# A change to a kernel

A Trainium2 kernel in raw Bass. Each change is traced through the code before it is run; then its result is given, and at the end why.

## The inputs

From the reference program:

~~~python
kernel_name = 'mk_audio_tower_d1_tok_audfeat4096_r4_644864'
~~~

The reference program's inputs, by name, type and shape:

~~~text
x: float32 [16, 64, 2048]
L0_tok_conv_in_w: float32 [128, 64, 7]
L0_tok_dw_w: float32 [128, 1, 5]
L0_tok_dw_b: float32 [128]
L0_tok_pw_w: float32 [128, 128, 1]
L0_tok_gn1_w: float32 [128]
L0_tok_gn1_b: float32 [128]
L0_tok_gn2_w: float32 [128]
L0_tok_gn2_b: float32 [128]
L0_attn_w_qa: float32 [1024, 384]
L0_attn_g_qa: float32 [384]
L0_attn_w_qb: float32 [384, 6144]
L0_attn_w_kva: float32 [1024, 192]
L0_attn_g_kva: float32 [128]
L0_attn_w_kvb: float32 [128, 8192]
L0_attn_w_o: float32 [4096, 1024]
L0_ffn_W_base: float32 [1024, 1024]
L0_ffn_b_base: float32 [1024]
L0_ffn_W_router: float32 [8, 1024]
L0_ffn_A: float32 [8, 16, 1024]
L0_ffn_B: float32 [8, 1024, 16]
~~~

## The kernel

This version passes the check below. Parts that the changes do not touch are left out, as marked.

~~~python
from contextlib import ExitStack
import concourse.bass as bass
from concourse import mybir
F32 = mybir.dt.float32
F16 = mybir.dt.float16
I32 = mybir.dt.int32
ALU = mybir.AluOpType
ACT = mybir.ActivationFunctionType
AX = mybir.AxisListType
B, CI, T, CH = 16, 64, 2048, 128
TAPS, PAD, DW_TAPS, DW_PAD = 7, 3, 5, 2
XW = T + 2 * PAD
PAIRS = (TAPS + 1) // 2
D = T // 2
P = 128
KT = D // P
QR, KVR, RD, NH = 384, 128, 64, 32
QT = QR // P
QK = RD + 128
TOK = B * CH
CHUNK = 512
HEADS = 4
GROUPS = NH // HEADS
QUAD = 4
QUADS = B // QUAD
ROUNDS = GROUPS * QUADS
RAW_Q, RAW_K, RAW_V, RAW_O, RAW_R = 0, QR, QR + P, QR + 2 * P, QR + 2 * P + D
# ... lines 28 to 37 left out
QC_S, KC_S = 2.0**6, 2.0**6
KR_S, QRO_S = 2.0**7, 2.0**7
WP_S, WR_S, M_S = 2.0**9, 2.0**8, 2.0**10
QP_S = QC_S * WP_S / 2.0**7
PR_S = 2.0**12
O_S = 2.0**8
# ... lines 44 to 60 left out
def wait_apart(eng, passed, *waits):
    for sem, value in waits:
        eng.wait_ge(sem, value)
    eng.sem_inc(passed, 1)
class Chain:
    def __init__(self, eng, sem, batch, per, passed=None):
        self.eng, self.sem, self.base, self.per, self.n = eng, sem, batch * per, per, 0
        self.passed = passed
    def __call__(self, ins, apart=True):
        self.n += 1
        assert self.n <= self.per
        ins.then_inc(self.sem, 1)
        if self.n < self.per and apart:
            if self.passed:
                wait_apart(self.eng, self.passed, (self.sem, self.base + self.n))
            else:
                self.eng.wait_ge(self.sem, self.base + self.n)
# ... lines 78 to 83 left out
def token_phase(nc, keep, raw_loaded, x_d, wc_d, wqk_d, pw_d, rows_d, params_d, consts_d, heads_d):
    AHEAD, MID, HID, PROJ, TAIL = -2, 1, 2, 3, 4
    LAST = B - 1
    with ExitStack() as ctx:
        def sb(name, shape, dt=F32):
            return ctx.enter_context(nc.sbuf_tensor(name, shape, dt))
        def pb(name):
            return ctx.enter_context(nc.psum_tensor(name, [P, CHUNK], F32))
        def sem(name):
            return ctx.enter_context(nc.semaphore(name))
        x_f = keep["wide0"]
        x_h = [keep["wide1"][:, :].bitcast(F16)[:, i * XW:(i + 1) * XW] for i in range(2)]
        x_l = [sb(f"x_l{i}", [P, XW], F16) for i in range(2)]
# ... lines 97 to 99 left out
        dw_h, dw_l = sb("dw_h", [P, D], F16), sb("dw_l", [P, D], F16)
        hid = sb("hid", [P, D])
        ht_h, ht_l = sb("ht_h", [P, D], F16), sb("ht_l", [P, D], F16)
        q_g, k_g, k_n = sb("q_g", [P, QR]), sb("k_g", [P, KVR]), sb("k_n", [P, KVR])
        diag = sb("diag", [P, P])
        kr_a, kr_b, kr2 = sb("kr_a", [P, RD]), sb("kr_b", [P, RD]), sb("kr2", [P, 2 * RD])
# ... lines 106 to 112 left out
        junk = sb("junk", [P, QR], F16)
        ss, rv, ry, rt, nrm, rinv = (sb(n, [P, 2]) for n in ("ss", "rv", "ry", "rt", "nrm", "rinv"))
        conv_ps = [pb("conv_ps0"), pb("conv_ps1")]
        stat_ps, turn_ps = pb("stat_ps"), pb("turn_ps")
        pw_ps = [pb("pw_ps0"), pb("pw_ps1")]
        q_ps, kv_ps = pb("q_ps"), pb("kv_ps")
        raw = {n: keep["resid"][:, (B - 6) * D + at:(B - 6) * D + at + width] for n, at, width in (
# ... lines 120 to 126 stand in the diff
         st1_ready, st2_ready, stat_done, s_copied, gn_step, gelu1_done, dw_step, dw_hi, dw_lo, pw_done,
         bn2_done, gelu2_done, bn3_step, ln_step, hid_done, ht_done, ht_hi, ht_lo, proj_done, ss_done,
         rms_step, rinv_done, q_taken, diag_done, kn_done, kr_step, tail1_done, tail2_done, t1_hi, t1_lo,
         kc_hi, kc_lo, t2_hi, t2_lo) = (sem(n) for n in (
             "pool_passed dve_passed zeroed zeroed_x x_loaded x_hi x_lo conv_done y1_copied bn1_done "
             "st1_ready st2_ready stat_done s_copied gn_step gelu1_done dw_step dw_hi dw_lo pw_done "
             "bn2_done gelu2_done bn3_step ln_step hid_done ht_done ht_hi ht_lo proj_done ss_done "
# ... lines 134 to 137 left out
        params, gains, resid = keep["params"], keep["gains"], keep["resid"]
        ident = keep["consts"][:, 0:P]
        cos, sin = keep["consts"][:, P:P + RD], keep["consts"][:, P + RD:P + 2 * RD]
# ... lines 141 to 148 left out
        def need(eng, sem, value, most):
            if isinstance(value, int):
# ... lines 151 to 153 left out
            eng.wait_ge(sem, value)
        @block.sync
        def _(sp):
            def load(b):
                sp.dma_start(x_f[0:CI, PAD:PAD + T], x_d[bass.ds(b, 1), :, :].rearrange("a c t -> (a c) t")
                             ).then_inc(x_loaded, 16)
                sp.dma_start(x_f[CI:P, PAD - 1:PAD - 1 + T],
                             x_d[bass.ds(b, 1), :, :].rearrange("a c t -> (a c) t")).then_inc(x_loaded, 16)
            sp.dma_start(raw["wc"], wc_d).then_inc(w_loaded["wc"], 16)
            sp.wait_ge(zeroed_x, 2)
            load(0)
            sp.dma_start(keep["params"][:, :], params_d).then_inc(w_loaded["params"], 16)
            sp.dma_start(raw["pw"], pw_d).then_inc(w_loaded["pw"], 16)
            sp.dma_start(raw["wqk"], wqk_d).then_inc(w_loaded["wqk"], 16)
            sp.dma_start(keep["consts"][:, :], consts_d).then_inc(w_loaded["consts"], 16)
            sp.dma_start(keep["gains"][:, :], rows_d.partition_broadcast(P)).then_inc(w_loaded["gains"], 16)
            with sp.Fori(1, B) as b:
                sp.wait_ge(x_hi, b)
                sp.wait_ge(x_lo, b)
                load(b)
            sp.wait_ge(x_hi, B)
            sp.wait_ge(x_lo, B)
            sp.dma_start(keep["wide0"][:, 0:RAW], heads_d[0, :, :]).then_inc(raw_loaded[0], 16)
            sp.wait_ge(conv_done, 4 * B)
            sp.dma_start(keep["wide1"][:, 0:RAW], heads_d[1, :, :]).then_inc(raw_loaded[1], 16)
        @block.scalar
        def _(act):
            scales = {"wc": CW_S, "pw": PW_S, "wqk": AW_S}
            def weights_high(n, at=slice(None)):
                act.wait_ge(w_loaded[n], 16)
                act.activation(keep[f"{n}_h"][:, at], raw[n][:, at], ACT.Copy, scale=scales[n]
                               ).then_inc(w_hi[n], 1)
            def x_high(b, p):
                act.wait_ge(x_loaded, b * 32 + 32)
                need(act, conv_done, b * 4 - 4, 4 * B)
                act.activation(x_h[p][:, :], x_f[:, :], ACT.Copy).then_inc(x_hi, 1)
            def copy_y1(i, p, c):
# ... lines 191 to 193 left out
                act.activation(y1[p][:, c * CHUNK:(c + 1) * CHUNK], conv_ps[c % 2][:, :], ACT.Copy
                               ).then_inc(y1_copied, 1)
                if isinstance(i, int) and i == 1:
                    weights_high("wqk", QUARTERS[c])
            def hidden_high(b, hf):
                act.wait_ge(ht_done, b * 2 + (hf + 1))
                if hf == 0:
                    need(act, proj_done, b, B)
                act.activation(ht_h[:, hf * CHUNK:(hf + 1) * CHUNK], turn_ps[:, :], ACT.Copy,
                               scale=LN_S).then_inc(ht_hi, 1)
# ... lines 204 to 212 stand in the diff
                    x_high(1, 1)
                if ok(PROJ):
                    hidden_high(i - PROJ, 0)
                if ok(0):
                    copy_y1(i, p, 1)
                if ok(PROJ):
# ... lines 219 to 226 left out
                if ok(HID):
                    b = i - HID
                    act.wait_ge(gn_step, i * GN_STEPS)
                    for hf in range(2):
                        act.activation(resid[:, bass.ds(b * D + hf * CHUNK, CHUNK)], pw_ps[hf][:, :],
                                       ACT.Gelu, bias=c12[:, 3:4], scale=c12[:, 2:3]).then_inc(gelu2_done, 1)
                if ok(TAIL):
                    b = i - TAIL
                    act.wait_ge(kn_done, b + 1)
                    act.activation(keep["kc_h"][:, bass.ds(b * P, P)], k_n[:, :], ACT.Copy, scale=KC_S
# ... lines 237 to 239 left out
                if ok(TAIL):
                    b = i - TAIL
                    act.wait_ge(tail1_done, b + 1)
                    act.activation(keep["qct_h"][:, :, bass.ds(b * P, P)],
                                   turn_ps[:, 0:QR].rearrange("p (k n) -> p k n", k=QT),
                                   ACT.Copy, scale=QC_S).then_inc(t1_hi, 1)
                    act.activation(keep["kct_h"][:, bass.ds(b * P, P)], turn_ps[:, QR:QR + P],
                                   ACT.Copy, scale=KC_S).then_inc(t1_hi, 1)
                if ok(MID):
# ... lines 249 to 251 left out
                    act.activation(dw_h[:, :], dw[:, :], ACT.Copy, scale=DW_S).then_inc(dw_hi, 1)
# ... lines 253 to 279 left out
        def _(pool):
# ... lines 281 to 284 left out
            pool.memset(keep["mean_mat"][:, :], 1.0 / P).then_inc(zeroed, 1)
# ... lines 286 to 288 left out
            def group_norms(i):
                waits = [(s_copied, i)]
                if not isinstance(i, int) or i >= 2:
                    waits.append((gelu1_done, i - MID if not isinstance(i, int) else min(i - MID, B)))
                if not isinstance(i, int) or i >= 3:
                    waits.append((gelu2_done, i * 2 - 2 * HID))
                wait_apart(pool, pool_passed, *waits)
# ... lines 296 to 306 left out
            def latent_scales(b):
                waits = [(ss_done, b * 2 + 2)]
                if not isinstance(b, int) or b >= 1:
                    waits.append((rinv_done, b))
                wait_apart(pool, pool_passed, *waits)
# ... lines 312 to 318 left out
            def layer_norm(b):
                waits = [(bn3_step, b * 3 + 3)]
                if not isinstance(b, int) or b >= 1:
                    waits.append((hid_done, b))
                wait_apart(pool, pool_passed, *waits)
# ... lines 324 to 341 left out
            pool.wait_ge(w_loaded["params"], 16)
            pipeline(pool, body, AHEAD, lags, TAIL)
        @block.vector
        def _(dve):
            dve.memset(x_f[:, 0:PAD], 0.0).then_inc(zeroed_x, 1)
            dve.memset(x_f[:, PAD - 1 + T:], 0.0).then_inc(zeroed_x, 1)
            def low(out, src, scale, high, done):
                dve.scalar_tensor_tensor(out=out, in0=src, scalar=scale, in1=high, op0=ALU.mult,
                                         op1=ALU.subtract).then_inc(done, 1)
# ... lines 351 to 353 left out
            def stats1(i, p, c):
                dve.wait_ge(y1_copied, i * 4 + (c + 1))
                dve.bn_stats(bn1[:, c, :], y1[p][:, c * CHUNK:(c + 1) * CHUNK]).then_inc(bn1_done, 1)
# ... lines 357 to 363 left out
            def tap(b, k):
                if k == 0:
                    dve.wait_ge(gelu1_done, b + 1)
                    need(dve, dw_lo, b, B)
                    dve.tensor_scalar(dw[:, :], g1[:, 0:2 * D:2], params[:, 0:1], params[:, 5:6],
                                      ALU.mult, ALU.add).then_inc(dw_step, 1)
                else:
                    dve.wait_ge(dw_step, b * DW_TAPS + k)
                    dve.scalar_tensor_tensor(out=dw[:, :], in0=g1[:, k:k + 2 * D - 1:2],
                                             scalar=params[:, k:k + 1], in1=dw[:, :],
                                             op0=ALU.mult, op1=ALU.add).then_inc(dw_step, 1)
# ... lines 375 to 378 left out
            def take_latents(b):
# ... lines 380 to 387 left out
                dve.tensor_tensor(kr_a[:, :], kv_ps[:, KVR:KVR + RD], cos, ALU.mult).then_inc(kr_step, 1)
# ... lines 389 to 398 left out
            def latent_norms(b):
# ... lines 400 to 406 left out
                dve.tensor_scalar(diag[:, :], ident, rinv[:, 0:1], None, ALU.mult).then_inc(diag_done, 1)
                dve.tensor_scalar(k_n[:, :], k_g[:, :], rinv[:, 1:2], None, ALU.mult).then_inc(kn_done, 1)
            def body(i, p, ok):
# ... lines 410 to 414 left out
                if isinstance(i, int) and i == 2:
                    for n in ("consts", "gains"):
                        dve.wait_ge(w_loaded[n], 16)
# ... lines 418 to 449 left out
                if ok(HID):
# ... lines 451 to 455 left out
                    waits = [(bn3_step, b * 3 + 2)]
                    if not isinstance(b, int) or b >= 1:
                        waits.append((ln_step, b * LN_STEPS))
                    wait_apart(dve, dve_passed, *waits)
# ... lines 460 to 463 left out
                if ok(0):
                    stats1(i, p, 3)
                    waits = [(bn1_done, i * 4 + 4)]
                    if not isinstance(i, int) or i >= 1:
                        waits.append((stat_done, i))
                    wait_apart(dve, dve_passed, *waits)
# ... lines 470 to 493 left out
            dve.wait_ge(w_loaded["params"], 16)
            pipeline(dve, body, -1, lags, TAIL)
        @block.tensor
        def _(pe):
# ... lines 498 to 543 left out
            def body(i, p, ok):
# ... lines 545 to 547 left out
                if isinstance(i, int) and i == 3:
                    pe.wait_ge(w_lo["wqk"], 4)
                    pe.wait_ge(w_loaded["consts"], 16)
# ... lines 551 to 570 left out
                if ok(TAIL):
# ... lines 572 to 578 left out
                    pe.transpose(turn_ps[:, QR:QR + P], k_n[:, :], ident).then_inc(tail1_done, 1)
                if ok(PROJ):
                    project(i - PROJ, 1)
                if ok(TAIL):
# ... lines 583 to 585 left out
                    pe.transpose(turn_ps[:, 0:P], kr2[:, :], ident).then_inc(tail2_done, 1)
# ... lines 587 to 596 left out
class Round:
    def __init__(self, eng, t, parity=None):
        self.eng, self.t, self.known, self.kept = eng, t, isinstance(t, int), {}
        self.parity = t % 2 if self.known else parity
    def held(self, name, value, most):
        if name not in self.kept:
            self.kept[name] = fresh(self.eng, value, most)
        return self.kept[name]
    @property
    def slot(self):
        return self.held("slot", self.t * QUAD, ROUNDS * QUAD)
    @property
    def group(self):
        return self.held("group", self.t // QUADS, GROUPS)
    @property
    def side(self):
        return self.held("side", (self.t // QUADS) % 2, 1)
    @property
    def tok(self):
        return self.held("tok", (self.t % QUADS) * (QUAD * P), TOK - QUAD * P)
    @property
    def half(self):
        if self.parity is not None:
            return self.parity * (HEADS * CHUNK)
        return self.held("half", (self.t % 2) * (HEADS * CHUNK), HEADS * CHUNK)
    @property
    def place(self):
        return self.held("place", self.t % HEADS, HEADS - 1)
def attention_phase(nc, keep, raw_loaded, heads_d):
    with ExitStack() as ctx:
        def sb(name, shape, dt=F32):
            return ctx.enter_context(nc.sbuf_tensor(name, shape, dt))
        def pb(name, dt=F32):
            return ctx.enter_context(nc.psum_tensor(name, [P, CHUNK], dt))
        def sem(name):
            return ctx.enter_context(nc.semaphore(name))
        raws = [keep["wide0"], keep["wide1"]]
        wp_h, wp_l = sb("wp_h", [P, 2, QT, HEADS, P], F16), sb("wp_l", [P, 2, QT, HEADS, P], F16)
# ... lines 635 to 657 stand in the diff
        EXP_SCALE = QK ** -0.5 / (QP_S * KC_S)
        block = ctx.enter_context(nc.Block())
        def rounds(eng, start, body):
            def run(t, more, parity=None):
                def at(k):
                    if isinstance(t, int) and not 0 <= t + k < ROUNDS:
                        return None
                    return Round(eng, t + k if k else t, parity if k == 0 or parity is None else 1 - parity)
                body(at(-1), at(0), at(1), more)
            start()
            run(0, True)
            with eng.Fori(1, ROUNDS - HEADS - 2, 2) as t:
                run(t, True, 1)
                run(t + 1, True, 0)
            run(ROUNDS - HEADS - 1, True)
            with eng.Fori(ROUNDS - HEADS, ROUNDS - 1) as t:
                run(t, False)
# ... lines 675 to 686 stand in the diff
                act.activation(out, src, ACT.Copy, scale=scale).then_inc(done, 1)
            def prod_high(h, p, sd, k, part, bank, fresh):
                act.wait_ge(prod_done, h * 3 + part + 1)
                if part == 0:
                    high(wp_h[:, bass.ds(sd, 1), :, bass.ds(k, 1), :].rearrange("p a t k n -> p (a t) (k n)"),
                         bank[:, 0:QR].rearrange("p (t n) -> p t n", t=QT), WP_S, prod_hi)
                    if not fresh:
                        act.wait_ge(rope_done, h * 4 - 15)
                    high(wr_h[:, bass.ds(sd, 1), :, bass.ds(k * RD, RD)].rearrange("p a t n -> p (a t) n"),
                         raws[p][:, RAW_R:RAW].rearrange("p (t n) -> p t n", t=QT), WR_S, wr_hi)
                else:
                    if not fresh:
                        act.wait_ge(out_done, h * 8 - 31)
                    high(m_h[:, bass.ds((sd * HEADS + k) * D + (part - 1) * CHUNK, CHUNK)], bank[:, :],
                         M_S, prod_hi)
            def query_high(r, j, bank=qp_ps):
                act.wait_ge(qp_done, r.slot + (j + 1))
                if not r.known or r.t >= 2:
                    act.wait_ge(s_done, r.slot - 4)
                high(qp_h[:, bass.ds(r.half + j * CHUNK, CHUNK)], bank[:, :],
                     QP_S / (QC_S * WP_S), qp_hi)
            def rope_high(s):
# ... lines 709 to 715 stand in the diff
            def start():
                for h in range(HEADS):
                    for part in range(3):
                        prod_high(h, h % 2, 0, h, part, start_banks[(3 * h + part) % 4], True)
# ... lines 720 to 727 stand in the diff
                    act.wait_ge(wr_lo, now.t + HEADS)
                    load(now.t + HEADS + 1, 1 - now.parity)
                for j in range(QUAD):
# ... lines 731 to 755 stand in the diff
            def low(out, src, scale, high, done):
                dve.scalar_tensor_tensor(out=out, in0=src, scalar=scale, in1=high, op0=ALU.mult,
                                         op1=ALU.subtract).then_inc(done, 1)
            def prod_low(h, p, sd, k, part, bank):
                dve.wait_ge(prod_hi, h * 3 + part + 1)
                if part == 0:
                    at = (slice(None), bass.ds(sd, 1), slice(None), bass.ds(k, 1), slice(None))
                    low(wp_l[at].rearrange("p a t k n -> p (a t) (k n)"),
                        bank[:, 0:QR].rearrange("p (t n) -> p t n", t=QT), WP_S,
                        wp_h[at].rearrange("p a t k n -> p (a t) (k n)"), prod_lo)
                    dve.wait_ge(wr_hi, h + 1)
                    at = (slice(None), bass.ds(sd, 1), slice(None), bass.ds(k * RD, RD))
                    low(wr_l[at].rearrange("p a t n -> p (a t) n"),
                        raws[p][:, RAW_R:RAW].rearrange("p (t n) -> p t n", t=QT), WR_S,
                        wr_h[at].rearrange("p a t n -> p (a t) n"), wr_lo)
                else:
                    at = bass.ds((sd * HEADS + k) * D + (part - 1) * CHUNK, CHUNK)
                    low(m_l[:, at], bank[:, :], M_S, m_h[:, at], prod_lo)
            def query_low(r, j, bank=qp_ps):
                dve.wait_ge(qp_hi, r.slot + (j + 1))
                at = bass.ds(r.half + j * CHUNK, CHUNK)
                low(qp_l[:, at], bank[:, :], QP_S / (QC_S * WP_S), qp_h[:, at], qp_lo)
# ... lines 778 to 783 stand in the diff
                dve.tensor_tensor(rb[:, :, 0:HR], x[:, :, HR:RD],
                                  sin[:, None, 0:HR].broadcast_to([P, HEADS, HR]), ALU.mult
                                  ).then_inc(rot_step, 1)
                dve.tensor_tensor(rb[:, :, HR:RD], x[:, :, 0:HR],
# ... lines 788 to 799 stand in the diff
                dve.scalar_tensor_tensor(out=resid[:, at], in0=out_ps[hf][:, :], scalar=1.0 / (O_S * M_S),
                                         in1=resid[:, at], op0=ALU.mult, op1=ALU.add).then_inc(out_added, 1)
            def start():
# ... lines 803 to 809 stand in the diff
                for j in range(QUAD):
                    s = now.slot + j
                    dve.wait_ge(s_done, s + 1)
                    dve.tensor_reduce(mx[:, :], s_ps[:, :].rearrange("p (h n) -> p h n", h=HEADS), AX.X,
                                      ALU.max).then_inc(max_step, 1)
                    dve.wait_ge(max_step, s * 2 + 1)
                    if before or j:
                        dve.wait_ge(exp_done, s * 4)
                    dve.tensor_scalar(nmx[:, :], mx[:, :], -EXP_SCALE, None, ALU.mult).then_inc(max_step, 1)
                    if after or j < QUAD - 1:
                        rotate(s + 1)
                    dve.wait_ge(exp_done, s * 4 + 4)
                    dve.reciprocal(rrec[:, :], rsum[:, :]).then_inc(norm_step, 1)
                    dve.wait_ge(norm_step, s * 2 + 1)
                    dve.tensor_tensor(prob[:, :, :], prob[:, :, :],
                                      rrec[:, :, None].broadcast_to([P, HEADS, P]), ALU.mult
                                      ).then_inc(norm_step, 1)
# ... lines 827 to 845 stand in the diff
                    dve.wait_ge(out_added, ROUNDS * 8)
            rounds(dve, start, body)
        @block.tensor
        def _(pe):
            def products(h, p, part, bank, free):
                raw = raws[p]
                if part == 0:
                    pe.wait_ge(raw_loaded[p], (h - p) * 8 + 16)
                if not isinstance(free, int) or free > 0:
# ... lines 855 to 859 left out
                else:
                    at = RAW_O + (part - 1) * CHUNK
                    last = pe.matmul(bank[:, :], raw[:, RAW_V:RAW_V + P], raw[:, at:at + CHUNK],
                                     start=True, stop=True)
                last.then_inc(prod_done, 1)
            def queries(r, j, bank=qp_ps, free=0):
                pe.wait_ge(prod_lo, r.group * (3 * HEADS) + (3 * j + 1))
                if not r.known or r.t or j > free:
                    pe.wait_ge(qp_lo, r.slot + (j - free))
                side, tok = fresh(pe, r.side, 1), fresh(pe, r.tok, TOK - QUAD * P)
                n = 0
                for w, q in ((wp_h, qct_h), (wp_l, qct_h), (wp_h, qct_l)):
                    for k in range(QT):
                        last = pe.matmul(bank[:, :],
                                         w[:, bass.ds(side, 1), k, j, :].rearrange("p a n -> p (a n)"),
                                         q[:, k, bass.ds(tok, CHUNK)], start=n == 0, stop=n == 3 * QT - 1)
                        n += 1
                last.then_inc(qp_done, 1)
            def rope(r, j):
                if j == 0:
                    pe.wait_ge(wr_lo, r.group * HEADS + HEADS)
                if not r.known or r.t or j:
                    pe.wait_ge(rot_step, r.slot * 4 + (4 * j - 1))
                side, tok = fresh(pe, r.side, 1), fresh(pe, r.tok, TOK - QUAD * P)
# ... lines 884 to 901 left out
            def scores(r, j, operands):
# ... lines 903 to 905 left out
                if not r.known or r.t or j:
                    pe.wait_ge(exp_done, r.slot * 4 + 4 * j)
                out = [s_ps[:, h * P:(h + 1) * P] for h in range(HEADS)]
# ... lines 909 to 912 left out
                pe.wait_ge(zt_turned, r.slot * 16 + (16 * j + 16))
                for h in range(HEADS):
                    pe.matmul(out[h], zt[:, h, :], rope_h, start=False, stop=False)
                    last = pe.matmul(out[h], zt[:, h, :], rope_l, start=False, stop=h == HEADS - 1)
                last.then_inc(s_done, 1)
            def outputs(r, j):
                pe.wait_ge(o_lo, r.slot + (j + 1))
                if j == 0:
                    pe.wait_ge(prod_lo, r.group * (3 * HEADS) + 3 * HEADS)
                side = fresh(pe, r.side, 1)
                for hf in range(2):
                    if not r.known or r.t or j:
                        pe.wait_ge(out_added, r.slot * 2 + (j * 2 + hf - 1))
                    for h in range(HEADS):
                        at = bass.ds(side * (HEADS * D) + (h * D + hf * CHUNK), CHUNK)
                        pe.matmul(out_ps[hf][:, :], ot_h[:, h, :], m_h[:, at], start=h == 0, stop=False)
                        pe.matmul(out_ps[hf][:, :], ot_h[:, h, :], m_l[:, at], start=False, stop=False)
                        last = pe.matmul(out_ps[hf][:, :], ot_l[:, h, :], m_h[:, at], start=False,
                                         stop=h == HEADS - 1)
                    last.then_inc(out_done, 1)
            def start():
# ... lines 934 to 940 stand in the diff
                for j in range(QUAD):
                    s = now.slot + j
                    scores(now, j, operands)
                    if after or j < QUAD - 1:
                        if j < QUAD - 1:
                            rope(now, j + 1)
                        else:
                            rope(after, 0)
                    if before or j:
                        if j:
# ... lines 951 to 973 stand in the diff
def ffn_phase(nc, keep, wb_d, ha_d, lb_d, bias_d, out_d):
    with ExitStack() as ctx:
        def sb(name, shape, dt=F32):
            return ctx.enter_context(nc.sbuf_tensor(name, shape, dt))
        def pb(name):
            return ctx.enter_context(nc.psum_tensor(name, [P, CHUNK], F32))
        def sem(name):
            return ctx.enter_context(nc.semaphore(name))
        stage = sb("stage", [P, KT, D])
        raw_ha, raw_lb = sb("raw_ha", [P, KT * HA]), sb("raw_lb", [P, D])
        wb_h, wb_l = sb("wb_h", [P, KT, D], F16), sb("wb_l", [P, KT, D], F16)
        ha_h, ha_l = sb("ha_h", [P, KT, HA], F16), sb("ha_l", [P, KT, HA], F16)
        lb_h, lb_l = sb("lb_h", [P, D], F16), sb("lb_l", [P, D], F16)
        bias = sb("bias", [P, D])
        hid = sb("hid2", [P, D])
        ht_h = [sb(f"fht_h{i}", [P, D], F16) for i in range(2)]
        ht_l = [sb(f"fht_l{i}", [P, D], F16) for i in range(2)]
# ... lines 991 to 1000 left out
        hwt_h, hwt_l = sb("hwt_h", [P, P], F16), sb("hwt_l", [P, P], F16)
        turn_ps = [pb("fturn0"), pb("fturn1")]
        ha_ps, hwt_ps = pb("ha_ps"), pb("hwt_ps")
        out_ps = [[pb(f"fout{i}{j}") for j in range(2)] for i in range(2)]
        (pool_passed, dve_passed, filled, powered, ln_step, coef, hid_done, biased, ht_done, ht_hi, ht_lo, ha_done, route_step, ex_done, hw_done,
         hwt_done, hwt_hi, hwt_lo, out_done, result_done, split_hi, split_lo, small_hi, small_lo) = (
            sem(n) for n in (
                "fpool_passed fdve_passed filled fpowered fln_step fcoef fhid_done biased fht_done fht_hi fht_lo ha_done route_step ex_done "
                "hw_done hwt_done hwt_hi hwt_lo fout_done result_done split_hi split_lo small_hi small_lo").split())
        stage_loaded = [sem(f"stage_loaded{k}") for k in range(KT)]
        small_loaded = [sem(f"small_loaded{i}") for i in range(3)]
        stored = [sem(f"stored{i}") for i in range(2)]
# ... lines 1013 to 1015 left out
        resid, ident = keep["resid"], keep["consts"][:, 0:P]
# ... lines 1017 to 1019 left out
        def _(sp):
            sp.dma_start(raw_ha[:, :], ha_d).then_inc(small_loaded[0], 16)
            for k in range(KT):
                sp.dma_start(stage[:, k, :], wb_d[:, k, :]).then_inc(stage_loaded[k], 16)
                if k == 3:
                    sp.dma_start(bias[:, :], bias_d.partition_broadcast(P)).then_inc(small_loaded[2], 16)
            sp.dma_start(raw_lb[:, :], lb_d).then_inc(small_loaded[1], 16)
            def store(b, p):
                sp.wait_ge(result_done, b * 2 + 2)
# ... lines 1029 to 1033 left out
            for p in range(2):
                sp.wait_ge(stored[p], B // 2 * 16)
        @block.scalar
        def _(act):
# ... lines 1038 to 1040 left out
            def split_weights(tiles):
                for k in tiles:
                    act.wait_ge(stage_loaded[k], 16)
                    act.activation(wb_h[:, k, :], stage[:, k, :], ACT.Copy, scale=AW_S).then_inc(split_hi, 1)
            def body(i, p, ok):
# ... lines 1046 to 1055 left out
                if ok(0):
# ... lines 1057 to 1059 left out
                    act.activation(hwt_h[:, :], hwt_ps[:, 0:P], ACT.Copy, scale=HW_S * UN).then_inc(hwt_hi, 1)
                if ok(-1):
                    for hf in range(2):
                        act.wait_ge(ht_done, i * 2 + hf + 3)
                        act.activation(ht_h[1 - p][:, hf * CHUNK:(hf + 1) * CHUNK], turn_ps[hf][:, :],
                                       ACT.Copy, scale=LN_S).then_inc(ht_hi, 1)
                if isinstance(i, int) and i == -1:
                    split_weights(range(EARLY, KT))
                    act.wait_ge(small_loaded[1], 16)
                    act.activation(lb_h[:, :], raw_lb[:, :], ACT.Copy, scale=LB_S).then_inc(small_hi, 1)
# ... lines 1070 to 1072 left out
        def _(pool):
            def body(i, p, ok):
                later = not isinstance(i, int)
                if ok(0):
# ... lines 1077 to 1085 left out
                    at = bass.ds(i * D, D)
                    pool.tensor_tensor(resid[:, at], resid[:, at], bias[:, :], ALU.add).then_inc(biased, 1)
# ... lines 1088 to 1091 left out
        def _(dve):
            def low(out, src, scale, high, done):
                dve.scalar_tensor_tensor(out=out, in0=src, scalar=scale, in1=high, op0=ALU.mult,
                                         op1=ALU.subtract).then_inc(done, 1)
# ... lines 1096 to 1101 left out
            def body(i, p, ok):
# ... lines 1103 to 1149 left out
                if ok(0):
# ... lines 1151 to 1153 left out
                    for hf in range(2):
                        dve.wait_ge(out_done, i * 2 + hf + 1)
                        dve.scalar_tensor_tensor(out=result[p][:, hf * CHUNK:(hf + 1) * CHUNK],
                                                 in0=out_ps[p][hf][:, :], scalar=UN,
                                                 in1=resid[:, bass.ds(i * D + hf * CHUNK, CHUNK)],
                                                 op0=ALU.mult, op1=ALU.add).then_inc(result_done, 1)
# ... lines 1160 to 1164 left out
        def _(pe):
            def body(i, p, ok):
                later = not isinstance(i, int)
                if ok(0):
# ... lines 1169 to 1191 left out
                    pe.transpose(hwt_ps[:, 0:P], hw[:, :, :].rearrange("p e r -> p (e r)"), ident
                                 ).then_inc(hwt_done, 1)
                    base(1, range(KT // 2, KT))
                if ok(-1):
                    pe.wait_ge(hid_done, i + 2)
                    for hf in range(2):
                        if later or i >= 0:
                            pe.wait_ge(ht_lo, i * 2 + hf + 1)
                        for k in range(4):
                            last = pe.transpose(turn_ps[hf][:, k * P:(k + 1) * P],
                                                hid[:, (4 * hf + k) * P:(4 * hf + k + 1) * P], ident)
                        last.then_inc(ht_done, 1)
                if ok(0):
# ... lines 1205 to 1207 left out
                    for hf in range(2):
                        sl = slice(hf * CHUNK, (hf + 1) * CHUNK)
                        pe.matmul(out_ps[p][hf][:, :], hwt_h[:, :], lb_h[:, sl], start=False, stop=False)
                        pe.matmul(out_ps[p][hf][:, :], hwt_h[:, :], lb_l[:, sl], start=False, stop=False)
                        pe.matmul(out_ps[p][hf][:, :], hwt_l[:, :], lb_h[:, sl], start=False, stop=True
                                  ).then_inc(out_done, 1)
            pe.wait_ge(small_lo, 1)
            pipeline(pe, body, -1, [-1, 0], 2)
def build(nc, x_d, wc_d, pw_d, wqk_d, rows_d, params_d, consts_d, heads_d, wb_d, ha_d, lb_d, bias_d, out_d):
    nc.disable_value_cache = True
    with ExitStack() as whole:
# ... lines 1219 to 1225 stand in the diff
            keep.update(make(first_two, [(f"wide{i}", (P, XW), F32) for i in range(2)]))
            raw_loaded = [first_two.enter_context(nc.semaphore(f"raw_loaded{i}")) for i in range(2)]
            with ExitStack() as first:
                keep.update(make(first, [
                    ("params", (P, 10), F32), ("gains", (P, QR + KVR), F32),
                    ("wc_h", (P, PAIRS * CH), F16), ("wc_l", (P, PAIRS * CH), F16),
                    ("pw_h", (P, CH), F16), ("pw_l", (P, CH), F16),
                    ("wqk_h", (P, KT * (QR + KVR + RD)), F16), ("wqk_l", (P, KT * (QR + KVR + RD)), F16)]))
# ... lines 1234 to 1238 left out
def rotary_tables(np):
    inv_freq = 1.0 / np.float32(10000.0) ** (np.arange(0, RD, 2, dtype=np.float32) / np.float32(RD))
# ... lines 1241 to 1243 left out
def kernel(**inputs):
# ... lines 1245 to 1251 left out
    wqk = wqk.reshape(KT, P, QR + KVR + RD).transpose(1, 0, 2).reshape(P, -1)
# ... lines 1253 to 1272 left out
    args = [nc.dram_tensor(n, v.shape, mybir.dt.from_np(v.dtype), kind="ExternalInput").ap()
            for n, v in arrays.items()]
    args.append(nc.dram_tensor("tower_out", (B, CH, D), F32, kind="ExternalOutput").ap())
# ... lines 1276 to 1278 left out
~~~

## The check

Each version is built for the chip and then run in the instruction-level simulator with its race detector on. The run must end, and the outputs must be finite and agree with the reference within bounds. A version can fail by a data race, a semaphore race, a deadlock, NaN or inf, wrong values, a read of memory that it has not written, or a refusal by the build. The simulator fills memory that was never written with NaN and refuses most reads of bytes that still belong to an earlier tile.

## Change 1, to the kernel above

~~~diff
--- before.py
+++ after.py
@@ -120,7 +120,6 @@
             ("wc", 0, PAIRS * CH), ("pw", PAIRS * CH, CH), ("wqk", PAIRS * CH + CH, KT * (QR + KVR + RD)))}
         w_loaded = {n: sem(f"{n}_loaded") for n in ("wc", "pw", "wqk", "consts", "params", "gains")}
         w_hi, w_lo = {n: sem(f"{n}_hi") for n in raw}, {n: sem(f"{n}_lo") for n in raw}
-        ident_done = sem("ident_done")
         quarter = KT * (QR + KVR + RD) // 4
         QUARTERS = [slice(k * quarter, (k + 1) * quarter) for k in range(4)]
         (pool_passed, dve_passed, zeroed, zeroed_x, x_loaded, x_hi, x_lo, conv_done, y1_copied, bn1_done,
@@ -204,9 +203,6 @@
             def body(i, p, ok):
                 if isinstance(i, int) and i == 0:
                     weights_high("pw")
-                if isinstance(i, int) and i == 2:
-                    act.wait_ge(w_loaded["consts"], 16)
-                    act.activation(keep["ident_h"][:, :], ident, ACT.Copy).then_inc(ident_done, 1)
                 if ok(0):
                     copy_y1(i, p, 0)
                 if isinstance(i, int) and i == 0:
@@ -635,23 +631,24 @@
         wr_h, wr_l = sb("wr_h", [P, 2, QT, HEADS * RD], F16), sb("wr_l", [P, 2, QT, HEADS * RD], F16)
         m_h, m_l = sb("m_h", [P, 2 * HEADS * D], F16), sb("m_l", [P, 2 * HEADS * D], F16)
         qp_h, qp_l = sb("qp_h", [P, 2 * HEADS * CHUNK], F16), sb("qp_l", [P, 2 * HEADS * CHUNK], F16)
-        ra, rb, rz = (sb(n, [P, HEADS, RD]) for n in ("ra", "rb", "rz"))
+        ra, rb = (sb(n, [P, HEADS, RD]) for n in ("ra", "rb"))
         z = sb("z", [P, HEADS, 2 * RD], F16)
         zt = sb("zt", [P, HEADS, P], F16)
         prob = sb("prob", [P, HEADS, P])
-        pt_h, pt_l = sb("pt_h", [P, CHUNK], F16), sb("pt_l", [P, CHUNK], F16)
+        p_h, p_l = sb("p_h", [P, CHUNK], F16), sb("p_l", [P, CHUNK], F16)
+        pt_h, pt_l = sb("pt_h", [P, HEADS, P], F16), sb("pt_l", [P, HEADS, P], F16)
         ot_h, ot_l = sb("ot_h", [P, HEADS, P], F16), sb("ot_l", [P, HEADS, P], F16)
         mx, nmx, rsum, rrec = (sb(n, [P, HEADS]) for n in ("mx", "nmx", "rsum", "rrec"))
         qp_ps, prod_ps, rope_ps = pb("qp_ps"), pb("prod_ps"), pb("rope_ps")
-        s_ps, pt_ps, out_ps = pb("s_ps"), pb("pt_ps"), [pb("out_ps0"), pb("out_ps1")]
+        s_ps, av_ps, out_ps = pb("s_ps"), pb("av_ps"), [pb("out_ps0"), pb("out_ps1")]
         start_banks = [prod_ps, s_ps, *out_ps]
         (prod_done, prod_hi, prod_lo, wr_hi, wr_lo, qp_done, qp_hi, qp_lo, rope_done, rot_step,
-         z_hi, z_lo, zt_turned, sp_passed, s_done, max_step, exp_done, norm_step, pt_done, pt_hi, pt_lo,
+         z_hi, z_lo, zt_turned, sp_passed, act_passed, s_done, max_step, exp_done, norm_step, p_hi, p_lo, hi_turned, lo_turned,
          av_done, o_hi, o_lo, out_done, out_added) = (sem(n) for n in (
              "prod_done prod_hi prod_lo wr_hi wr_lo qp_done qp_hi qp_lo rope_done rot_step "
-             "z_hi z_lo zt_turned sp_passed s_done max_step exp_done norm_step pt_done pt_hi pt_lo "
+             "z_hi z_lo zt_turned sp_passed act_passed s_done max_step exp_done norm_step p_hi p_lo hi_turned lo_turned "
              "av_done o_hi o_lo out_done out_added").split())
-        resid, ident, ident_h = keep["resid"], keep["consts"][:, 0:P], keep["ident_h"]
+        resid = keep["resid"]
         cos, sin = keep["consts"][:, P:P + RD], keep["consts"][:, P + RD:P + 2 * RD]
         qct_h, qct_l, kct_h, kct_l = keep["qct_h"], keep["qct_l"], keep["kct_h"], keep["kct_l"]
         kc_h, kc_l, kr_h, kr_l = keep["kc_h"], keep["kc_l"], keep["kr_h"], keep["kr_l"]
@@ -675,12 +672,14 @@
             run(ROUNDS - 1, False)
         @block.sync
         def _(sp):
-            sp.wait_ge(z_lo, 1)
-            sp.dma_start_transpose(zt[:, :, :], z[:, :, :].rearrange("p h n -> p (h n)")).then_inc(zt_turned, 16)
+            def turn(s):
+                wait_apart(sp, sp_passed, (p_hi, s + 1), *([] if isinstance(s, int) else [(av_done, s)]))
+                sp.dma_start_transpose(pt_h[:, :, :], p_h[:, :]).then_inc(hi_turned, 16)
+                wait_apart(sp, sp_passed, (p_lo, s + 1))
+                sp.dma_start_transpose(pt_l[:, :, :], p_l[:, :]).then_inc(lo_turned, 16)
+            turn(0)
             with sp.Fori(1, ROUNDS * QUAD) as s:
-                wait_apart(sp, sp_passed, (z_lo, s + 1), (s_done, s))
-                sp.dma_start_transpose(zt[:, :, :], z[:, :, :].rearrange("p h n -> p (h n)")
-                                       ).then_inc(zt_turned, 16)
+                turn(s)
         @block.scalar
         def _(act):
             def high(out, src, scale, done):
@@ -709,7 +708,14 @@
                 act.wait_ge(rot_step, s * 4 + 4)
                 if not isinstance(s, int) or s >= 1:
                     act.wait_ge(zt_turned, s * 16)
-                high(z[:, :, 0:RD], rz[:, :, :], QRO_S / (QC_S * WR_S), z_hi)
+                high(z[:, :, 0:RD], ra[:, :, :], QRO_S / (QC_S * WR_S), z_hi)
+            def turn_rope(s):
+                waits = [(z_lo, s + 1)]
+                if not isinstance(s, int) or s >= 1:
+                    waits.append((s_done, s))
+                wait_apart(act, act_passed, *waits)
+                act.dma_start_transpose(zt[:, :, :], z[:, :, :].rearrange("p h n -> p (h n)")
+                                        ).then_inc(zt_turned, 16)
             def load(h, p):
                 act.dma_start(raws[p][:, 0:RAW], heads_d[bass.ds(h, 1), :, :].rearrange("a p n -> (a p) n")
                               ).then_inc(raw_loaded[p], 16)
@@ -720,8 +726,9 @@
                     if h < HEADS - 1:
                         act.wait_ge(wr_lo, h + 1)
                         load(h + 2, h % 2)
-                    query_high(Round(act, 0), h, (qp_ps, pt_ps)[h % 2])
+                    query_high(Round(act, 0), h, (qp_ps, av_ps)[h % 2])
                 rope_high(0)
+                turn_rope(0)
             def body(before, now, after, more):
                 if more and (not now.known or now.t + HEADS + 1 < NH):
                     act.wait_ge(prod_done, now.t * 3 + 3 * HEADS)
@@ -731,25 +738,27 @@
                     s = now.slot + j
                     act.wait_ge(max_step, s * 2 + 2)
                     if before or j:
-                        act.wait_ge(pt_done, s)
+                        act.wait_ge(p_lo, s)
                     for h in range(HEADS):
                         act.activation(prob[:, h, :], s_ps[:, h * P:(h + 1) * P], ACT.Exp,
                                        bias=nmx[:, h:h + 1], scale=EXP_SCALE,
                                        accum_out=rsum[:, h:h + 1]).then_inc(exp_done, 1)
                     if after or j < QUAD - 1:
                         rope_high(s + 1)
-                    act.wait_ge(pt_done, s + 1)
+                    act.wait_ge(norm_step, s * 2 + 2)
                     if before or j:
-                        act.wait_ge(av_done, s)
-                    high(pt_h[:, :], pt_ps[:, :], PR_S, pt_hi)
+                        act.wait_ge(hi_turned, s * 16)
+                    high(p_h[:, :], prob[:, :, :].rearrange("p h n -> p (h n)"), PR_S, p_hi)
+                    if after or j < QUAD - 1:
+                        turn_rope(s + 1)
                     if after:
                         query_high(after, j)
+                    if more and j:
+                        prod_high(now.t + HEADS, now.parity, now.side * -1 + 1, now.place, j - 1, prod_ps, False)
                     act.wait_ge(av_done, s + 1)
                     if before or j:
                         act.wait_ge(out_done, s * 2)
-                    high(ot_h[:, :, :].rearrange("p h n -> p (h n)"), pt_ps[:, :], O_S / (PR_S * KC_S), o_hi)
-                    if more and j:
-                        prod_high(now.t + HEADS, now.parity, now.side * -1 + 1, now.place, j - 1, prod_ps, False)
+                    high(ot_h[:, :, :].rearrange("p h n -> p (h n)"), av_ps[:, :], O_S / (PR_S * KC_S), o_hi)
             rounds(act, start, body)
         @block.vector
         def _(dve):
@@ -778,6 +787,8 @@
             HR = RD // 2
             def rotate(s):
                 dve.wait_ge(rope_done, s + 1)
+                if not isinstance(s, int) or s >= 1:
+                    dve.wait_ge(z_lo, s)
                 x = rope_ps[:, 0:HEADS * RD].rearrange("p (h n) -> p h n", h=HEADS)
                 dve.tensor_tensor(ra[:, :, :], x, cos[:, None, :].broadcast_to([P, HEADS, RD]), ALU.mult
                                   ).then_inc(rot_step, 1)
@@ -788,12 +799,10 @@
                                   sin[:, None, HR:RD].broadcast_to([P, HEADS, HR]), ALU.mult
                                   ).then_inc(rot_step, 1)
                 dve.wait_ge(rot_step, s * 4 + 3)
-                if not isinstance(s, int) or s >= 1:
-                    dve.wait_ge(z_hi, s)
-                dve.tensor_tensor(rz[:, :, :], ra[:, :, :], rb[:, :, :], ALU.add).then_inc(rot_step, 1)
+                dve.tensor_tensor(ra[:, :, :], ra[:, :, :], rb[:, :, :], ALU.add).then_inc(rot_step, 1)
             def rope_low(s):
                 dve.wait_ge(z_hi, s + 1)
-                low(z[:, :, RD:2 * RD], rz[:, :, :], QRO_S / (QC_S * WR_S), z[:, :, 0:RD], z_lo)
+                low(z[:, :, RD:2 * RD], ra[:, :, :], QRO_S / (QC_S * WR_S), z[:, :, 0:RD], z_lo)
             def add_out(r, j, hf):
                 dve.wait_ge(out_done, r.slot * 2 + (j * 2 + hf + 1))
                 at = bass.ds(r.tok * (D // P) + (j * D + hf * CHUNK), CHUNK)
@@ -803,7 +812,7 @@
                 for h in range(HEADS):
                     for part in range(3):
                         prod_low(h, h % 2, 0, h, part, start_banks[(3 * h + part) % 4])
-                    query_low(Round(dve, 0), h, (qp_ps, pt_ps)[h % 2])
+                    query_low(Round(dve, 0), h, (qp_ps, av_ps)[h % 2])
                 rotate(0)
                 rope_low(0)
             def body(before, now, after, more):
@@ -827,19 +836,21 @@
                     behind = (now, j - 1) if j else (before, QUAD - 1)
                     if behind[0]:
                         add_out(*behind, 0)
+                    dve.wait_ge(p_hi, s + 1)
+                    if before or j:
+                        dve.wait_ge(lo_turned, s * 16)
+                    low(p_l[:, :], prob[:, :, :].rearrange("p h n -> p (h n)"), PR_S, p_h[:, :], p_lo)
                     if after or j < QUAD - 1:
                         rope_low(s + 1)
                     if behind[0]:
                         add_out(*behind, 1)
-                    dve.wait_ge(pt_hi, s + 1)
-                    low(pt_l[:, :], pt_ps[:, :], PR_S, pt_h[:, :], pt_lo)
                     if after:
                         query_low(after, j)
-                    dve.wait_ge(o_hi, s + 1)
-                    low(ot_l[:, :, :].rearrange("p h n -> p (h n)"), pt_ps[:, :], O_S / (PR_S * KC_S),
-                        ot_h[:, :, :].rearrange("p h n -> p (h n)"), o_lo)
                     if more and j:
                         prod_low(now.t + HEADS, now.parity, now.side * -1 + 1, now.place, j - 1, prod_ps)
+                    dve.wait_ge(o_hi, s + 1)
+                    low(ot_l[:, :, :].rearrange("p h n -> p (h n)"), av_ps[:, :], O_S / (PR_S * KC_S),
+                        ot_h[:, :, :].rearrange("p h n -> p (h n)"), o_lo)
                 if not after:
                     for hf in range(2):
                         add_out(now, QUAD - 1, hf)
@@ -934,7 +945,7 @@
                 for h in range(HEADS):
                     for part in range(3):
                         products(h, h % 2, part, start_banks[(3 * h + part) % 4], 3 * h + part - 3)
-                    queries(Round(pe, 0), h, (qp_ps, pt_ps)[h % 2], 1)
+                    queries(Round(pe, 0), h, (qp_ps, av_ps)[h % 2], 1)
                 rope(Round(pe, 0), 0)
             def body(before, now, after, more):
                 operands = score_operands(now, 0)
@@ -951,23 +962,21 @@
                             outputs(now, j - 1)
                         else:
                             outputs(before, QUAD - 1)
-                    pe.wait_ge(norm_step, s * 2 + 2)
-                    if before or j:
-                        pe.wait_ge(o_lo, s)
-                    for h in range(HEADS):
-                        turned = pe.transpose(pt_ps[:, h * P:(h + 1) * P], prob[:, h, :], ident)
-                    turned.then_inc(pt_done, 1)
                     if after:
                         queries(after, j)
                     if j < QUAD - 1:
                         operands = score_operands(now, j + 1)
-                    pe.wait_ge(pt_lo, s + 1)
-                    at = bass.ds(now.tok + j * P, P)
-                    pe.matmul(pt_ps[:, :], kc_h[:, at], pt_h[:, :], start=True, stop=False)
-                    pe.matmul(pt_ps[:, :], kc_l[:, at], pt_h[:, :], start=False, stop=False)
-                    pe.matmul(pt_ps[:, :], kc_h[:, at], pt_l[:, :], start=False, stop=True).then_inc(av_done, 1)
                     if more and j:
                         products(now.t + HEADS, now.parity, j - 1, prod_ps, (now.t + HEADS) * 3 + (j - 1))
+                    if before or j:
+                        pe.wait_ge(o_lo, s)
+                    at = bass.ds(now.tok + j * P, P)
+                    probs_h, probs_l = (pt[:, :, :].rearrange("p h n -> p (h n)") for pt in (pt_h, pt_l))
+                    pe.wait_ge(hi_turned, s * 16 + 16)
+                    pe.matmul(av_ps[:, :], kc_h[:, at], probs_h, start=True, stop=False)
+                    pe.matmul(av_ps[:, :], kc_l[:, at], probs_h, start=False, stop=False)
+                    pe.wait_ge(lo_turned, s * 16 + 16)
+                    pe.matmul(av_ps[:, :], kc_h[:, at], probs_l, start=False, stop=True).then_inc(av_done, 1)
                 if not after:
                     outputs(now, QUAD - 1)
             rounds(pe, start, body)
@@ -1219,7 +1228,7 @@
         def make(ctx, shapes):
             return {n: ctx.enter_context(nc.sbuf_tensor(n, list(s), dt)) for n, s, dt in shapes}
         keep = make(whole, [("resid", (P, B * D), F32), ("consts", (P, P + 2 * RD), F32),
-                            ("ident_h", (P, P), F16), ("mean_mat", (P, P), F32)])
+                            ("mean_mat", (P, P), F32)])
         with ExitStack() as first_two:
             latents = [("qct", (P, QT, TOK)), ("kct", (P, TOK)), ("kc", (P, TOK)), ("kr", (P, TOK))]
             keep.update(make(first_two, [(f"{n}_{part}", s, F16) for n, s in latents for part in "hl"]))
~~~

### Trace

1. Hunks in order.
- Token phase: `ident_done` goes, and so does ACT's copy into `keep["ident_h"]` with its `consts` wait.
- Attention allocation: `rz` goes, `p_h`/`p_l` come, `pt_h`/`pt_l` become `[P, HEADS, P]`, bank `pt_ps` becomes `av_ps`. Semaphores `pt_*` become `p_hi p_lo hi_turned lo_turned`, and `act_passed` is new.
- SP: `turn(s)` transposes `p_h` and `p_l`. The transpose into `zt` moves to ACT as `turn_rope`.
- ACT: waits on `p_lo`, `norm_step`, `hi_turned`; `prod_high` moves ahead of the `av_done` wait.
- DVE: the rope sum is made in place in `ra`, with a `z_lo` wait at the top; `p_l` comes from `prob`; `prod_low` moves up.
- PE: four transposes per slot go; products precede the `av_ps` matmuls, which wait on the turned halves.
- Build: `ident_h` is no longer allocated.

2. Removed names. In attention, `ident` served the removed `pe.transpose`; the other printed uses of `ident` are in the token and FFN phases, which bind their own. Some scores and rope lines are left out and are not guessed at. ACT's lost `consts` wait protected only the removed copy: DVE has `dve.wait_ge(w_loaded[n], 16)` and PE has `pe.wait_ge(w_loaded["consts"], 16)`.

3. SBUF bytes per partition in attention.
- Kept: `resid` 65536, `consts` 1024, `mean_mat` 512, latents 24576 + 3×8192 = 49152, the two wide buffers 2×8216 = 16432. Sum 132656.
- Local: `wp` 12288, `wr` 6144, `m` 32768, `qp` 16384, `ra`/`rb` 2048, `z` 1024, `zt` 1024, `prob` 2048, `p` 2048, `pt` 2048, `ot` 2048, four small tensors 64. Sum 79936.
- Total 212592. The Trainium skill puts the usable part at about 208 KiB, so only a few hundred bytes remain; rounding the small tensors and the wides up to 32 bytes costs 80 of them. Before the change it was 768 less (+2048, −1024, −256). It fits on this count, tightly. PSUM stays at eight banks.

4. Is `prob` or `rsum` overwritten early? Exp of slot s waits `act.wait_ge(p_lo, s)`. That increment comes from `low(p_l...)` of slot s−1, which waited `p_hi` s, which in turn waited `norm_step` 2s. So both readers of `prob` and the reciprocal's read of `rsum` are finished. At s=0 there is no earlier slot.

5. Are `p_h` and `p_l` safe? `p_h` of slot s has two earlier readers: SP's transpose, covered by `act.wait_ge(hi_turned, s * 16)`, and DVE's subtraction, covered by `p_lo` ≥ s. `p_l` waits `lo_turned` s·16. Slot 1: 16 and 16; slot 511: 8176. Each transpose reads after `p_hi`/`p_lo` s+1.

6. Are `pt_h`/`pt_l` overwritten while PE reads? `turn(s)` in the loop waits `(av_done, s)`, raised by the last `av_ps` matmul of slot s−1. `turn(0)` has no predecessor. That same chain makes only one transpose at a time count on `hi_turned` and on `lo_turned`: slot s issues only after PE has seen s·16 on both. An intermediate DMA count therefore cannot meet a wait.

7. `zt` and `z`. `turn_rope(s)` waits `z_lo` s+1 and `s_done` s; PE raised the latter after reading `zt` of slot s−1, having waited `zt_turned` s·16. `rope_high(s)` still waits `zt_turned` s·16 before overwriting `z`. That is sound for both data and counts.

8. `ra` in place. `rotate(s)` overwrites `ra` after `dve.wait_ge(z_lo, s)`; `z_lo` implies `z_hi`, so both readers of the old sum are done. The sum itself waits `rot_step` 4s+3, and it reads and writes the same elements. `rb`'s old reader finished at `rot_step` 4s, which `rope_high` waited for. Order closed.

9. First use of `av_ps`. At start it holds query products for h=1 and h=3; slot 0 has no `o_lo` wait. Could the first `av_ps` matmul collide with DVE's `query_low` of h=3? `queries(after, 0)` with slot 4 and free 0 waits `qp_lo` ≥ 4 and stands earlier on PE in slot 0. Later slots use `o_lo` ≥ s, and the `o_lo` write is the last reader of the bank.

10. Cycle check, middle slot s.
- PE: scores, rope, outputs(s−1), queries, products, then the `av_ps` matmuls.
- ACT: exp, `rope_high(s+1)`, `p_h`, `turn_rope(s+1)`, query, product, then `ot_h`.
- DVE: maximum, rotate, normalise, `add_out` half 0, `p_l`, `rope_low(s+1)`, `add_out` half 1, query, product, `ot_l`.
- `turn_rope(s+1)` needs `z_lo` s+2. DVE needs `out_done` 2s−1 and `p_hi` s+1 for that; PE needs `o_lo` s from slot s−1. Nothing there needs a later ACT step.
- SP then turns both halves, PE raises `av_done`, and ACT and DVE finish. No cycle. In the last slot the `after` guard drops `turn_rope` and queries, and SP runs exactly 512 turns.

11. Moved products. Round 3, j=3: `queries(after, 3)` needs `prod_lo` 12+10 = 22, head 7 part 0, done at j=1. `rope(after, 0)` needs `wr_lo` 8, also from j=1. `prod_high` at j=2 waits `out_done` 8t+1, raised in slot 4t+1. All come earlier.

12. Values. The earlier code turned `prob` and then split it; now it is split with the same `PR_S` and the halves are turned. The `p_h` block for head h lands in `pt_h[:, h, :]`, the shape relation that `z` to `zt` already uses. 4096 fits fp16. The operands are 2-byte, 128 partitions, SBUF to SBUF, issued from SP and ACT, as the Trainium skill requires of a DMA transpose.

13. Two transpose streams. After `p_hi` s+1, SP's transposes of `p_h`/`p_l` and ACT's into `zt` may be in flight together; no line orders them. The Trainium skill warns that two transposing streams in flight can silently corrupt both outputs on silicon. The buffers are disjoint (`p_*`/`pt_*` against `z`/`zt`), with separate semaphores, so no memory or semaphore race as the check lists them follows. It is a real chip hazard, and whether the simulator models it is not shown.

14. Weighing. All buffer reuse and counts close. The riskiest new access is the overwrite of `p_h`, closed by `act.wait_ge(hi_turned, s * 16)` together with `act.wait_ge(p_lo, s)`. The remaining doubts are the overlapping transposes and the tight space margin. The forecast is a pass in this check.

Verdict before the run: it passes the check (chance of passing: 71 in 100).

### Result

The version failed with a data race.

~~~text
RaceCondition: Serialization hazard (transpose DMA then transpose DMA): the earlier instruction completes at semaphore $179 >= 16 and engine Activation has only waited for $179 >= 0 when the current instruction issues; two descriptor streams (different issuing engines or SWDGE queues) may have crossbar transposes in flight at the same time. On trn2 both complete with status ok while whole source rows can land in the wrong columns of both destinations. Make that engine wait for the value the earlier instruction completes at, its full completion count: a smaller count, or waiting only until the earlier instruction has issued, is not enough.
Earlier instruction:
I-4316 :  SP DmaTransposeAnt out=[dt.float16@pt_h_set:[[512, 128], [128, 4], [1, 128]]] in=[dt.float16@p_h_set:[[512, 128], [1, 512]]] tile_src_rows=16 tile_src_cols=128  update:S[hi_turned]+=16
Current instruction:
I-4401 : ACT DmaTransposeAnt out=[dt.float16@zt_set:[[512, 128], [128, 4], [1, 128]]] in=[dt.float16@z_set:[[512, 128], [1, 512]]] tile_src_rows=16 tile_src_cols=128  update:S[zt_turned]+=16
~~~

## Trying a fix

Step 13 found this hazard but judged it outside the check. Here I-4316 is SP's turn of `p_h` into `pt_h`, completing at `hi_turned` 16; I-4401 is ACT's `turn_rope`, which never waits on that semaphore. The moved issue line is at fault; SP should own every transpose.

~~~diff
--- before.py
+++ after.py
@@ -644,8 +644,8 @@
         start_banks = [prod_ps, s_ps, *out_ps]
         (prod_done, prod_hi, prod_lo, wr_hi, wr_lo, qp_done, qp_hi, qp_lo, rope_done, rot_step,
-         z_hi, z_lo, zt_turned, sp_passed, act_passed, s_done, max_step, exp_done, norm_step, p_hi, p_lo, hi_turned, lo_turned,
+         z_hi, z_lo, zt_turned, sp_passed, s_done, max_step, exp_done, norm_step, p_hi, p_lo, hi_turned, lo_turned,
          av_done, o_hi, o_lo, out_done, out_added) = (sem(n) for n in (
              "prod_done prod_hi prod_lo wr_hi wr_lo qp_done qp_hi qp_lo rope_done rot_step "
-             "z_hi z_lo zt_turned sp_passed act_passed s_done max_step exp_done norm_step p_hi p_lo hi_turned lo_turned "
+             "z_hi z_lo zt_turned sp_passed s_done max_step exp_done norm_step p_hi p_lo hi_turned lo_turned "
              "av_done o_hi o_lo out_done out_added").split())
         resid = keep["resid"]
@@ -674,4 +674,7 @@
         def _(sp):
             def turn(s):
+                wait_apart(sp, sp_passed, (z_lo, s + 1), *([] if isinstance(s, int) else [(s_done, s)]))
+                sp.dma_start_transpose(zt[:, :, :], z[:, :, :].rearrange("p h n -> p (h n)")
+                                       ).then_inc(zt_turned, 16)
                 wait_apart(sp, sp_passed, (p_hi, s + 1), *([] if isinstance(s, int) else [(av_done, s)]))
                 sp.dma_start_transpose(pt_h[:, :, :], p_h[:, :]).then_inc(hi_turned, 16)
@@ -710,11 +713,4 @@
                     act.wait_ge(zt_turned, s * 16)
                 high(z[:, :, 0:RD], ra[:, :, :], QRO_S / (QC_S * WR_S), z_hi)
-            def turn_rope(s):
-                waits = [(z_lo, s + 1)]
-                if not isinstance(s, int) or s >= 1:
-                    waits.append((s_done, s))
-                wait_apart(act, act_passed, *waits)
-                act.dma_start_transpose(zt[:, :, :], z[:, :, :].rearrange("p h n -> p (h n)")
-                                        ).then_inc(zt_turned, 16)
             def load(h, p):
                 act.dma_start(raws[p][:, 0:RAW], heads_d[bass.ds(h, 1), :, :].rearrange("a p n -> (a p) n")
@@ -729,5 +725,4 @@
                     query_high(Round(act, 0), h, (qp_ps, av_ps)[h % 2])
                 rope_high(0)
-                turn_rope(0)
             def body(before, now, after, more):
                 if more and (not now.known or now.t + HEADS + 1 < NH):
@@ -750,6 +745,4 @@
                         act.wait_ge(hi_turned, s * 16)
                     high(p_h[:, :], prob[:, :, :].rearrange("p h n -> p (h n)"), PR_S, p_hi)
-                    if after or j < QUAD - 1:
-                        turn_rope(s + 1)
                     if after:
                         query_high(after, j)
~~~

SP now issues `zt`, `pt_h` and `pt_l` in that order for each of 512 slots, so there is one transposing stream. The old `z_lo` and `s_done` waits stay with `zt`. DVE makes `p_l` of slot s before `z_lo` s+2, matching SP's order, so no cycle appears. ACT loses waits, but its overwrites of `z` and `p_h` keep their own. The remaining risk is a later fault, such as a count or ordering slip in the moved products, that the first stop hid. Chance of passing: 86 in 100.

The patched version passed the check.

The pass confirms that one issuing engine for all three transposes cures the fault; the patched version was not run on a chip. It gives up issuing the turn into `zt` from ACT, so that turn is now issued only after SP has passed its waits for `p_hi`, `av_done` and `p_lo` of the slot before. The forecast's "512 slots" is false: `ROUNDS * QUAD` is 32 × 4 = 128. No other printed place needs mending.

## Why change 1 failed

The Trainium skill's DMA page states the rule: when two streams transpose, the later stream's first transpose must wait for the earlier stream's full completion count, whatever the buffers. On trn2 it records silent corruption of both destinations, so results on a chip could be wrong. Before the change the printed attention lines issued DMA transposes from `sp` alone. ACT's own `act.wait_ge(hi_turned, s * 16)` covers only earlier slots.

The trace in hindsight. The forecast before the run was wrong, at step 13. It said "no line orders them" and then dropped the finding because the buffers are disjoint and the semaphores separate, so that "no memory or semaphore race as the check lists them follows".

That counted only shared bytes and semaphores as races, although the step itself left open whether the simulator models the overlap. The hazard lies in the shared crossbar. The printed code settled the missing order: after `high(p_h..., p_hi)` the call `turn_rope(s + 1)` waits `(z_lo, s + 2)` and `(s_done, s + 1)`, with s the current slot, and neither depends on SP's transposes of that slot.

Step 12 cited the transpose's dtype and issuing-engine rules but treated SP and ACT only as legal issuers. Step 14 named the overlapping transposes merely as a doubt and still forecast a pass.

Three counts in the trace are also wrong, though none bears on the fault. SP runs 128 turns in the failing version and not the 512 of step 10. The last slot of step 5 is 127, with a count of 2032. The printed attention code allocates seven PSUM banks, not the eight of step 3.

To carry over. When a change moves or adds a DMA transpose on a second issuing engine or other transposing stream, check each handover, in either direction: the later stream's first transpose must wait for the earlier stream's full completion count, even when the buffers and semaphores are disjoint.
